# A change to a kernel

A Trainium2 kernel in raw Bass. Each change is traced through the code before it is run; then its result is given, and at the end why.

## The inputs

From the reference program:

~~~python
kernel_name = 'mk_seq_preln_d1_jaxref_r4_a0181b'
_drawn_inputs = setup_inputs
def setup_inputs(seed: int=0):
    np.random.seed(seed)
    _w = jnp.asarray
    def _L0_attn_setup():
        import jax, jax.numpy as jnp
        import numpy as np
        import math
        D_MODEL = 256
        NUM_HEADS = 16
        D_K = D_MODEL // NUM_HEADS
        THETA = 10000.0
        MAX_SEQ_LEN = 512
        B, S = (2, 512)
        def _trunc_normal(key, shape, std):
            x = jax.random.normal(key, shape, dtype=jnp.float32) * std
            return jnp.clip(x, -3.0 * std, 3.0 * std)
        def _rope(x):
            seq_len, d_k = (x.shape[-2], x.shape[-1])
            freqs = 1.0 / THETA ** (jnp.arange(0, d_k, 2, dtype=jnp.float32) / d_k)
            angles = jnp.arange(seq_len, dtype=jnp.float32)[:, None] * freqs[None, :]
            cos, sin = (jnp.cos(angles), jnp.sin(angles))
            x_even, x_odd = (x[..., 0::2], x[..., 1::2])
            x_even_rot = x_even * cos - x_odd * sin
            x_odd_rot = x_even * sin + x_odd * cos
            out = jnp.stack([x_even_rot, x_odd_rot], axis=-1)
            return out.reshape(x.shape)
        key = jax.random.key(seed)
        kx, kq, kk, kv, ko = jax.random.split(key, 5)
        std = math.sqrt(2.0 / (D_MODEL + D_MODEL))
        return {'x': jax.random.normal(kx, (B, S, D_MODEL), dtype=jnp.float32), 'Wq': _trunc_normal(kq, (D_MODEL, D_MODEL), std), 'Wk': _trunc_normal(kk, (D_MODEL, D_MODEL), std), 'Wv': _trunc_normal(kv, (D_MODEL, D_MODEL), std), 'Wo': _trunc_normal(ko, (D_MODEL, D_MODEL), std)}
    _L0_attn_in = _L0_attn_setup()
    def _L0_ffn_setup():
        import jax, jax.numpy as jnp
        import numpy as np
        B, S, D = (4, 512, 256)
        N_EXPERTS, EXPERT_SIZE = (16, 64)
        WIDTH = N_EXPERTS * EXPERT_SIZE
        key = jax.random.key(seed)
        k_x, k_w1, k_w2, k_g = jax.random.split(key, 4)
        x = jax.random.normal(k_x, (B, S, D), dtype=jnp.float32)
        w1 = jax.random.normal(k_w1, (D, WIDTH), dtype=jnp.float32) / np.sqrt(D).astype(np.float32)
        b1 = jnp.zeros((WIDTH,), dtype=jnp.float32)
        w2 = jax.random.normal(k_w2, (WIDTH, D), dtype=jnp.float32) / np.sqrt(WIDTH).astype(np.float32)
        b2 = jnp.zeros((D,), dtype=jnp.float32)
        return {'x': x, 'w1': w1, 'b1': b1, 'w2': w2, 'b2': b2}
    _L0_ffn_in = _L0_ffn_setup()
    _d = {'L0_attn_x': _L0_attn_in['x'], 'L0_attn_Wq': _L0_attn_in['Wq'], 'L0_attn_Wk': _L0_attn_in['Wk'], 'L0_attn_Wv': _L0_attn_in['Wv'], 'L0_attn_Wo': _L0_attn_in['Wo'], 'L0_ffn_w1': _L0_ffn_in['w1'], 'L0_ffn_b1': _L0_ffn_in['b1'], 'L0_ffn_w2': _L0_ffn_in['w2'], 'L0_ffn_b2': _L0_ffn_in['b2']}
    _x0 = _d['L0_attn_x']
    _d['L0_attn_x'] = jax.random.normal(jax.random.fold_in(jax.random.key(seed), 1), (4, 2048, 256), dtype=_x0.dtype)
    del _x0
    return _d
def setup_inputs(seed=0):
    import zlib
    import numpy as np
    out = dict(_drawn_inputs(seed))
    spreads = {'L0_ffn_b1': (0.0, 0.1), 'L0_ffn_b2': (0.0, 0.1)}
    factors = {}
    for name, (base, spread) in spreads.items():
        noise = np.random.default_rng([zlib.crc32(name.encode()), seed]).standard_normal(out[name].shape)
        drawn = base * np.exp(spread * noise) if base else spread * noise
        out[name] = jnp.asarray(drawn.astype(out[name].dtype))
    for name, factor in factors.items():
        out[name] = (out[name] * factor).astype(out[name].dtype)
    return out
~~~

## The kernel

This version passes the check below. Parts that the changes do not touch are left out, as marked.

~~~python
from contextlib import ExitStack
import numpy as np
import concourse.bass as bass
from concourse import mybir
ALU = mybir.AluOpType
ACT = mybir.ActivationFunctionType
AX = mybir.AxisListType
F32 = mybir.dt.float32
F16 = mybir.dt.float16
P = 128
B, S, D, H, F = 4, 2048, 256, 16, 1024
DK = D // H
CH = 512
NC = S // CH
TPC = CH // P
NCHUNK = B * NC
KD = D // P
KF = F // P
G = 4
NG = H // G
GC = G * DK
NIT = B * NG
EPS = 1e-5
SX = 64.0
SH = 16.0
SQK = SX * SX
ROLE_ROWS = 3 * DK
MAXROW = ROLE_ROWS
HROWS = 64
MROWS = 32
NP = G // 2
STEPS = [(c, kb) for c in range(NC) for kb in range(TPC * (c + 1))]
NS = len(STEPS)
CHUNK_END = [max(s for s in range(NS) if STEPS[s][0] == c) for c in range(NC)]
CHUNK_START = [min(s for s in range(NS) if STEPS[s][0] == c) for c in range(NC)]
HALF_STEP = CHUNK_END[NC // 2 - 1] + 1
PAIRS = NP * NS
NDIAG = NC * TPC
MASKED = -1e30
def is_diagonal(s):
    c, kb = STEPS[s]
    return kb >= TPC * c
def diagonals(s):
    return sum(is_diagonal(t) for t in range(s))
def terms(a_hi, a_lo, b_hi, b_lo):
    return ((a_hi, b_hi), (a_hi, b_lo), (a_lo, b_hi))
def load_m(sp, ops, qk_d, i, p):
    for j in range(G):
        rows = slice(MROWS * j, MROWS * j + DK)
        for qk, dst in ((0, ops.mq[rows, p]), (1, ops.mk[rows, p])):
            src = qk_d[bass.ds(i, 1), 0, qk, DK * j:DK * (j + 1), :].rearrange("a r t -> (a r) t")
            sp.dma_start(dst, src).then_inc(ops.m_in[p], 16)
def load_a(sp, ops, qk_d, i, p):
    for qk, roles in ((0, (0, 1, 0)), (1, (0, 0, 1))):
        for r, hl in enumerate(roles):
            for jj in range(2):
                rows = slice(HROWS * jj + DK * r, HROWS * jj + DK * (r + 1))
                dst = (ops.ak if qk else ops.aq)[rows, p]
                src = qk_d[bass.ds(i, 1), hl, qk].rearrange("a (jp jj r) t -> (a jj) r jp t", jj=2, r=DK)
                sp.dma_start(dst, src[jj]).then_inc(ops.a_in[p], 16)
def load_x(sp, ops, x, n, p):
    sp.dma_start(ops.xin[:, p], x[bass.ds(n * CH, CH), :].rearrange("(t p) d -> p t d", p=P)).then_inc(ops.x_in[p], 16)
def load_att(sp, ops, att_d, b, cc, p):
    for dst, hl in ((ops.att_hi, 0), (ops.att_lo, 1)):
        for g in range(NG):
            src = att_d[hl, bass.ds(NG * b + g, 1), :, cc * CH:(cc + 1) * CH].rearrange(
                "a (j r) t -> (a j) r t", r=2 * DK)[:, 0:DK, :]
            sp.dma_start(dst[GC * (g % 2):GC * (g % 2 + 1), p, g // 2, :], src).then_inc(ops.att_in[p], 16)
class Operands:
    def __init__(self, nc, ctx):
        self.mq = ctx.enter_context(nc.sbuf_tensor("mq", [P, 2, S], F16))
        self.mk = ctx.enter_context(nc.sbuf_tensor("mk", [P, 2, S], F16))
        self.aq = ctx.enter_context(nc.sbuf_tensor("aq", [P, 2, NP, S], F16))
        self.ak = ctx.enter_context(nc.sbuf_tensor("ak", [P, 2, NP, S], F16))
        self.ident = ctx.enter_context(nc.sbuf_tensor("ident_sb", [P, P], F32))
        self.mask = ctx.enter_context(nc.sbuf_tensor("mask_sb", [P, CH], F32))
        self.const_in = ctx.enter_context(nc.semaphore("const_in"))
        self.xin = ctx.enter_context(nc.sbuf_tensor("xin3", [P, 2, TPC, D], F32))
        self.att_hi = ctx.enter_context(nc.sbuf_tensor("att_hi", [P, 2, KD, CH], F16))
        self.att_lo = ctx.enter_context(nc.sbuf_tensor("att_lo", [P, 2, KD, CH], F16))
        self.x_in = [ctx.enter_context(nc.semaphore(f"x_in{p}")) for p in range(2)]
        self.att_in = [ctx.enter_context(nc.semaphore(f"att_in{p}")) for p in range(2)]
        self.m_in = [ctx.enter_context(nc.semaphore(f"m_in{p}")) for p in range(2)]
        self.a_in = [ctx.enter_context(nc.semaphore(f"a_in{p}")) for p in range(2)]
def stage1(nc, x, w_qkv, cos_d, sin_d, ident_d, mask_d, qk_d, v_d, ops):
    with ExitStack() as ctx:
        def sb(name, shape, dt):
            return ctx.enter_context(nc.sbuf_tensor(name, shape, dt))
        def sem(name):
            return ctx.enter_context(nc.semaphore(name))
        NW = 3 * D
# ... lines 92 to 111 left out
        ps = ctx.enter_context(nc.psum_tensor("s1_ps", [P, 8, CH], F32))
        XT_BANK, QK_BANK, V_BANK = 0, 2, 6
# ... lines 114 to 128 left out
        MANY = NC + 1
# ... lines 130 to 184 left out
        def _(pe):
            def transposes(n, p):
                pe.wait_ge(xn_done, n + 1)
                if not isinstance(n, int) or n > 0:
                    pe.wait_ge(xlo_done, n)
                for k in range(KD):
                    for t in range(TPC):
                        last = nc.tensor.transpose(ps[:, XT_BANK + k, t * P:(t + 1) * P],
                                                   xn[:, p, t, k * P:(k + 1) * P], ops.ident[:])
                last.then_inc(xt_ready, 1)
            def project_qk(n, p, g):
                pe.wait_ge(rot_read, NG * n + g + 1)
                mm = [(w, xt, k) for w, xt in terms(w_hi, w_lo, xt_hi, xt_lo) for k in range(KD)]
                for q, (w, xt, k) in enumerate(mm):
                    last = nc.tensor.matmul(ps[:, QK_BANK + g], w[:, k, 2 * GC * g:2 * GC * (g + 1)], xt[:, p, k],
                                            start=q == 0, stop=q == len(mm) - 1)
                last.then_inc(qk_ready, 1)
            def project_v(n, p):
                for pair in range(2):
                    pe.wait_ge(v_copied, 2 * n + pair + 1)
                    for t in range(2):
                        mm = [(xt, w, k) for xt, w in terms(xt_hi, xt_lo, w_hi, w_lo) for k in range(KD)]
                        for q, (xt, w, k) in enumerate(mm):
                            tt = 2 * pair + t
                            last = nc.tensor.matmul(ps[:, V_BANK + pair, t * D:(t + 1) * D],
                                                    xt[:, p, k, tt * P:(tt + 1) * P], w[:, k, 2 * D:3 * D],
                                                    start=q == 0, stop=q == len(mm) - 1)
                    last.then_inc(v_ready, 1)
            def step(n, cc, b, first, left):
                p = cc % 2
                pe.wait_ge(xlo_done, n + 1)
                project_qk(n, p, 0)
                project_qk(n, p, 1)
                if left > 1:
                    transposes(n + 1, 1 - p)
                project_qk(n, p, 2)
                project_qk(n, p, 3)
                project_v(n, p)
            pe.wait_ge(ident_in, 16)
            transposes(0, 0)
            pe.wait_ge(w_done, 1)
            steps(step, pe)
# ... lines 227 to 297 left out
        def _(pool):
            nc.gpsimd.memset(vst[:], 1.0 / SX).then_inc(v_preset, 1)
            for buffer in (ops.mq, ops.mk, ops.aq):
                nc.gpsimd.memset(buffer[:].bitcast(F32), 0.0).then_inc(ops_preset, 1)
            pool.wait_ge(trig_in, 32)
            with pool.Fori(0, B) as b:
                for cc in range(NC):
                    for g in range(NG):
                        u = NG * (NC * b + cc) + g
                        tok = slice(cc * CH, (cc + 1) * CH)
                        pool.wait_ge(rot_read, u + 1 + NG)
                        nc.gpsimd.tensor_tensor(rot_b[:, g], rot_b[:, g], sin[:, tok], ALU.mult).then_inc(rotsin_done, 1)
                        pool.wait_ge(rotsin_done, u + 1)
                        nc.gpsimd.tensor_tensor(rot_a[:, g], rot_a[:, g], rot_b[:, g], ALU.add).then_inc(rot_done, 1)
        @block.scalar
        def _(act):
# ... lines 314 to 339 left out
            def stage_v(n, pair):
                act.wait_ge(v_ready, 2 * n + pair + 1)
                act.wait_ge(v_out[pair], 16 * (n + 1))
                nc.scalar.activation(vst[:, pair, :, :, 0:DK],
                                     ps[:, V_BANK + pair].rearrange("p (t h e) -> p t h e", t=2, e=DK),
                                     ACT.Copy, scale=1.0 / SQK).then_inc(v_copied, 1)
            def step(n, cc, b, first, left):
                p = cc % 2
                if not first:
# ... lines 349 to 363 left out
            for n in range(2):
# ... lines 365 to 367 left out
                if n == 0:
                    act.wait_ge(w_in, 16)
                    nc.scalar.activation(w_hi[:], w_f[:], ACT.Copy, scale=SX).then_inc(whi_done, 1)
                    hi_xt(0, 0)
            act.wait_ge(v_preset, 1)
# ... lines 373 to 377 left out
def stage2(nc, x, qk_d, v_d, att_d, weight_ds, weights, ops):
    with ExitStack() as ctx:
        def sb(name, shape, dt):
            return ctx.enter_context(nc.sbuf_tensor(name, shape, dt))
        def sem(name):
            return ctx.enter_context(nc.semaphore(name))
        ident, mask = ops.ident, ops.mask
        mq, mk, aq, ak, m_in, a_in = ops.mq, ops.mk, ops.aq, ops.ak, ops.m_in, ops.a_in
        v = sb("s2_v", [P, 2, S // P, G, 2 * DK], F32)
        part = sb("s2_part", [P, 2, G, 8, NC], F32)
        qmax = sb("s2_qmax", [P, 2, G * 8], F32)
        nrow = sb("s2_nrow", [G * 8, 2, P], F16)
        prob = sb("s2_prob", [P, 2, G, CH], F32)
# ... lines 391 to 398 left out
        ps = ctx.enter_context(nc.psum_tensor("s2_ps", [P, 8, CH], F32))
        M_BANK, NM, S_BANK, SB, O_BANK = 0, 2, 4, 3, 7
        A_DMAS = 2 * 3 * 2
        part_preset = sem("s2_part_preset")
        v_in = [sem(f"s2_v_in{p}") for p in range(2)]
        m_ready, m_read = sem("s2_m_ready"), sem("s2_m_read")
# ... lines 405 to 408 left out
        s_ready, p_done, mask_done = sem("s2_s_ready"), sem("s2_p_done"), sem("s2_mask_done")
        pv_done, o_copied = sem("s2_pv_done"), sem("s2_o_copied")
# ... lines 411 to 413 left out
        M_BEFORE, M_ITER = PAIRS + 1, PAIRS + 2
        ROWS2_STEP, ROWS1_STEP = CHUNK_START[1] + 1, HALF_STEP + 1
        TURN_STEP = [CHUNK_START[2] + 2, CHUNK_START[2] + 5, CHUNK_START[3] + 3, CHUNK_START[1] + 1]
        BACK, SPLIT = 2, 4
        LATE = NC - 1
        ST = G * NS
        def m_use(i, s, pair):
            return M_BEFORE + i * M_ITER + NP * s + pair + (s > ROWS2_STEP) + (s > ROWS1_STEP)
        def rows_use(i, half):
            s = (ROWS1_STEP, ROWS2_STEP)[half]
            return M_BEFORE + i * M_ITER + NP * (s + 1) + (half == 0)
        assert 2 * M_ITER % NM == 0
        def bank_of(p, local):
            return M_BANK + 2 * ((M_BEFORE + p * M_ITER + local) % NM)
        def m_bank(p, s, pair):
            return bank_of(p, NP * s + pair + (s > ROWS2_STEP) + (s > ROWS1_STEP))
        def rows_bank(p, half):
            s = (ROWS1_STEP, ROWS2_STEP)[half]
            return bank_of(p, NP * (s + 1) + (half == 0))
        def second_rows_use(i, last):
            return M_BEFORE + i * M_ITER if last else rows_use(i, 1)
        def second_rows_bank(p, last):
            return bank_of(p, 0) if last else rows_bank(p, 1)
        def s_bank(s, j):
            return S_BANK + (G * s + j) % SB
        def read_before(i, s, j):
            u = G * s + j
            last_in_bank = u - SB if u >= SB else max(t for t in range(ST) if t % SB == u) - ST
            return ST * i + last_in_bank + 1
        def qtile(s):
            c, kb = STEPS[s]
            if is_diagonal(s):
                return TPC * (c + 1) - 1 - (kb - TPC * c), c
            return TPC * c + kb // c, kb % c
        block = ctx.enter_context(nc.Block())
        @block.sync
        def _(sp):
# ... lines 451 to 453 left out
            def rows(i, p, half, use):
                sp.wait_ge(m_read, NM + use + 1)
                for j in range(G):
                    row = HROWS * (j % 2) + MAXROW
                    sp.dma_start(aq[row:row + 1, p, j // 2, half * S // 2:(half + 1) * S // 2],
                                 nrow[8 * j:8 * j + 8, half, :]).then_inc(rows_in[half], 16)
            def store(i, c):
                sp.wait_ge(ylo_done, NC * i + c + 1 + 2)
                for hl, src in ((1, y_lo), (0, y_hi)):
                    dst = att_d[hl, bass.ds(i, 1), :, c * CH:(c + 1) * CH].rearrange("a p t -> (a p) t")
                    sp.dma_start(dst, src[:, c % 2]).then_inc(y_out[c % 2], 16)
            def iteration(i, p, first=False, last=False, load2=True):
                if load2:
                    sp.wait_ge(m_ready, M_BEFORE + i * M_ITER)
                    load_m(sp, ops, qk_d, i + 2, p)
                rows(i, p, 1, second_rows_use(i, last))
                if not first:
                    store(i - 1, NC - 1)
                if not last:
                    if not first:
                        sp.wait_ge(pv_done, NS * i + 2)
                    load_a(sp, ops, qk_d, i + 1, 1 - p)
                    load_v(i + 1, 1 - p)
                store(i, 0)
                if not last:
                    rows(i + 1, 1 - p, 0, rows_use(i, 0))
                if last:
                    for q in range(2):
                        sp.wait_ge(y_out[q], 32 * NG * NC // 2)
                    for n in range(2):
                        load_x(sp, ops, x, n, n)
                        load_att(sp, ops, att_d, 0, n, n)
                store(i, 1)
                store(i, 2)
            load_v(0, 0)
            for dst, src in zip(w_f, weight_ds):
                sp.dma_start(dst[:], src.rearrange("(k p) n -> p k n", p=P)).then_inc(w_in, 16)
            rows(0, 0, 0, M_BEFORE - 1)
            iteration(0, 0, first=True)
# ... lines 493 to 499 left out
            for p in range(2):
                sp.wait_ge(y_out[p], 16 * 2 * NIT * NC // 2)
        @block.tensor
        def _(pe):
            def max_pair(p, s, pair, use, bank):
                qt, kc = qtile(s)
                w = min(CH, (qt + 1) * P - kc * CH)
                pe.wait_ge(m_read, use + 1)
                for jj in range(2):
                    row = MROWS * (2 * pair + jj)
                    last = nc.tensor.matmul(ps[:, bank + jj, 0:w], mq[row:row + MROWS, p, qt * P:(qt + 1) * P],
                                            mk[row:row + MROWS, p, kc * CH:kc * CH + w], start=True, stop=True)
                last.then_inc(m_ready, 1)
            def max_rows(half, use, bank, qmax_count):
                pe.wait_ge(qmax_done, qmax_count)
                pe.wait_ge(m_read, use + 1)
                nc.tensor.transpose(ps[0:G * 8, bank, 0:P], qmax[:, half, :], ident[:]).then_inc(m_ready, 1)
            def score_tile(i, p, s, j):
                c, kb = STEPS[s]
                q0 = max(0, kb - TPC * c) * P
                pe.wait_ge(p_done, G + read_before(i, s, j))
                rows = slice(HROWS * (j % 2), HROWS * (j % 2 + 1))
                nc.tensor.matmul(ps[:, s_bank(s, j), q0:CH], ak[rows, p, j // 2, kb * P:(kb + 1) * P],
                                 aq[rows, p, j // 2, c * CH + q0:(c + 1) * CH], start=True, stop=True
                                 ).then_inc(s_ready, 1)
            def pv_step(i, p, s):
                c, kb = STEPS[s]
                q0 = max(0, kb - TPC * c) * P
                if kb == 0:
                    pe.wait_ge(o_copied, NC * i + c)
                if is_diagonal(s):
                    pe.wait_ge(mask_done, G * (NDIAG * i + diagonals(s) + 1))
                else:
                    pe.wait_ge(p_done, ST * i + G * s + G + G)
                for j in range(G):
                    last = nc.tensor.matmul(ps[32 * j:32 * j + 32, O_BANK, q0:CH], v[:, p, kb, j, :],
                                            prob[:, s % 2, j, q0:CH], start=kb == 0, stop=kb == TPC * (c + 1) - 1)
                last.then_inc(pv_done, 1)
            def iteration(i, p, use, first=False, last=False):
                pe.wait_ge(a_in[p], A_DMAS * 16 * (use + 1))
                pe.wait_ge(v_in[p], 16 * (use + 1))
                pe.wait_ge(rows_in[0], 16 * G * (i + 1))
                for s in range(NS):
                    if s == HALF_STEP:
                        pe.wait_ge(rows_in[1], 16 * G * (i + 1))
                    if not last:
                        if s == 0:
                            pe.wait_ge(m_in[1 - p], 128 * (use + (1 if p else 0) + 1))
                        max_pair(1 - p, s, 0, m_use(i, s, 0), m_bank(p, s, 0))
                    for j in range(SB):
                        score_tile(i, p, s, j)
                    if s > 0:
                        pv_step(i, p, s - 1)
                    elif not first:
                        pv_step(i - 1, 1 - p, NS - 1)
                    score_tile(i, p, s, G - 1)
                    if not last:
                        max_pair(1 - p, s, 1, m_use(i, s, 1), m_bank(p, s, 1))
                    if s == ROWS2_STEP:
                        max_rows(1, second_rows_use(i, last), second_rows_bank(p, last),
                                 2 * i + 2)
                    if s == ROWS1_STEP and not last:
                        max_rows(0, rows_use(i, 0), rows_bank(p, 0), 2 * i + 3)
            pe.wait_ge(m_in[0], 128)
            for s in range(NS):
                for pair in range(NP):
                    use = NP * s + pair + (s > ROWS1_STEP)
                    max_pair(0, s, pair, use, M_BANK + 2 * (use % NM))
                if s == ROWS1_STEP:
                    use = NP * (s + 1)
                    max_rows(0, use, M_BANK + 2 * (use % NM), 1)
            iteration(0, 0, 0, first=True)
# ... lines 572 to 575 left out
            pv_step(NIT - 1, 1, NS - 1)
        @block.vector
        def _(dve):
            def max_of_pair(s, pair, use, bank):
                qt, kc = qtile(s)
                w = min(CH, (qt + 1) * P - kc * CH)
                dve.wait_ge(m_ready, use + 1)
                if kc < qt // TPC:
                    nc.vector.tensor_reduce(part[:, qt // 8, 2 * pair:2 * pair + 2, qt % 8, kc], ps[:, bank:bank + 2, 0:w],
                                            AX.X, ALU.max).then_inc(m_read, 1)
                    return
                for jj in range(2):
                    dve.sem_inc(masking, 1)
                    last = nc.vector.tensor_tensor_reduce(
                        out=ps[:, bank + jj, 0:w], in0=ps[:, bank + jj, 0:w], in1=mask[:, CH - w:CH], scale=1.0,
                        scalar=MASKED, op0=ALU.add, op1=ALU.max,
                        accum_out=part[:, qt // 8, 2 * pair + jj, qt % 8, kc:kc + 1])
                last.then_inc(m_read, 1)
            def max_of_half(half, read):
                dve.wait_ge(m_read, read)
                nc.vector.tensor_reduce(qmax[:, half, :], part[:, half].rearrange("p j q k -> p (j q) k"), AX.X, ALU.max
                                        ).then_inc(qmax_done, 1)
            def rows_out(i, half, use, bank):
                dve.wait_ge(m_ready, use + 1)
                dve.wait_ge(rows_in[half], 16 * G * i)
                nc.vector.tensor_scalar(nrow[:, half, :], ps[0:G * 8, bank, 0:P], -1.0 / SQK, None, ALU.mult
                                        ).then_inc(m_read, 1)
            def turn(i, c):
                dve.wait_ge(o_copied, NC * i + c + 1)
                nc.vector.transpose(ot[:, c % 2].rearrange("p b r -> p (b r)"), o_sb[:, c % 2]).then_inc(ot_done, 1)
            def invert_sums(i, c):
                dve.wait_ge(ot_done, NC * i + c + 1)
                nc.vector.reciprocal(rsum[:, c % 2, :], ot[:, c % 2, :, DK]).then_inc(rsum_done, 1)
            def turn_back(i, c):
                dve.wait_ge(yt_done, NC * i + c + 1)
                nc.vector.transpose(y_sb[:, c % 2], yt[:, c % 2].rearrange("p b r -> p (b r)")).then_inc(y_done, 1)
            def iteration(i, p, first=False, last=False):
                for s in range(NS):
                    for pair in range(NP):
                        if not last:
                            max_of_pair(s, pair, m_use(i, s, pair), m_bank(p, s, pair))
                        if pair == 0:
                            for c in range(NC):
                                if s == TURN_STEP[c] + 1 and not (first and c == LATE):
                                    invert_sums(i - (c == LATE), c)
                    if s == ROWS2_STEP - 1:
                        max_of_half(1, NM + M_BEFORE + i * M_ITER)
                    if s == ROWS2_STEP:
                        rows_out(i, 1, second_rows_use(i, last), second_rows_bank(p, last))
                    if s == HALF_STEP and not last:
                        max_of_half(0, NM + m_use(i, HALF_STEP, 0))
                    if s == ROWS1_STEP and not last:
                        rows_out(i + 1, 0, rows_use(i, 0), rows_bank(p, 0))
                    for c in range(NC):
                        if first and c == LATE:
                            continue
                        if s == TURN_STEP[c]:
                            turn(i - (c == LATE), c)
                        if s == TURN_STEP[c] + BACK:
                            turn_back(i - (c == LATE), c)
            dve.sem_inc(m_read, NM)
            nc.vector.memset(part[:], -3e38).then_inc(part_preset, 1)
            dve.wait_ge(ops.const_in, 16)
            dve.wait_ge(part_preset, 1)
            for s in range(NS):
                for pair in range(NP):
                    use = NP * s + pair + (s > ROWS1_STEP)
                    max_of_pair(s, pair, use, M_BANK + 2 * (use % NM))
                if s == HALF_STEP:
                    max_of_half(0, NM + NP * HALF_STEP)
                if s == ROWS1_STEP:
                    use = NP * (s + 1)
                    rows_out(0, 0, use, M_BANK + 2 * (use % NM))
            iteration(0, 0, first=True)
            for u in range(NIT // 2 - 1):
                iteration(2 * u + 1, 1)
                iteration(2 * u + 2, 0)
            iteration(NIT - 1, 1, last=True)
# ... lines 654 to 657 left out
        def _(act):
            def copy_o(i, c):
                act.wait_ge(pv_done, NS * i + CHUNK_END[c] + 1 + 2)
                act.wait_ge(ylo_done, NC * i + c + 1)
                nc.scalar.copy(o_sb[:, c % 2], ps[:, O_BANK]).then_inc(o_copied, 1)
            def y_split(i, c):
                act.wait_ge(y_done, NC * i + c + 1)
                act.wait_ge(y_out[c % 2], 32 * (2 * i + c // 2))
                nc.scalar.copy(y_hi[:, c % 2], y_sb[:, c % 2]).then_inc(yhi_done, 1)
            def iteration(i, first=False):
                for s in range(NS):
                    c, kb = STEPS[s]
                    q0 = max(0, kb - TPC * c) * P
                    act.wait_ge(pv_done, NS * i + s + 1)
                    for j in range(G):
                        act.wait_ge(s_ready, ST * i + G * s + j + 1)
                        nc.scalar.activation(prob[:, s % 2, j, q0:CH], ps[:, s_bank(s, j), q0:CH], ACT.Exp,
                                             scale=1.0 / (SQK * DK ** 0.5)).then_inc(p_done, 1)
                    if s == 0 and not first:
                        copy_o(i - 1, NC - 1)
                    for cc in range(NC):
                        if cc != LATE and s == CHUNK_END[cc] + 1:
                            copy_o(i, cc)
                        if s == TURN_STEP[cc] + SPLIT and not (first and cc == LATE):
                            y_split(i - (cc == LATE), cc)
            act.sem_inc(p_done, G)
            iteration(0, first=True)
            for u in range(NIT // 2 - 1):
                iteration(2 * u + 1)
                iteration(2 * u + 2)
            iteration(NIT - 1)
            copy_o(NIT - 1, NC - 1)
            y_split(NIT - 1, NC - 1)
        @block.gpsimd
        def _(pool):
            pool.sem_inc(pv_done, 2)
            pool.sem_inc(ylo_done, 2)
            def mask_step(i, s):
                c, kb = STEPS[s]
                q0 = (kb - TPC * c) * P
                for j in range(G):
                    block = prob[:, s % 2, j, q0:q0 + P]
                    pool.wait_ge(p_done, ST * i + G * s + j + 1 + G)
                    pool.sem_inc(selecting, 1)
                    nc.gpsimd.affine_select(out=block, in_=block, compare_op=ALU.is_ge, fill=0.0, base=0,
                                            pattern=[[1, P]], channel_multiplier=-1).then_inc(mask_done, 1)
            def divide(i, c):
                pool.wait_ge(rsum_done, NC * i + c + 1)
                nc.gpsimd.tensor_tensor(yt[:, c % 2], ot[:, c % 2],
                                        rsum[:, c % 2, :].unsqueeze(2).to_broadcast([P, CH // 32, 32]), ALU.mult
                                        ).then_inc(yt_done, 1)
            def y_split(i, c):
                pool.wait_ge(yhi_done, NC * i + c + 1)
                nc.gpsimd.tensor_tensor(y_lo[:, c % 2], y_sb[:, c % 2], y_hi[:, c % 2], ALU.subtract).then_inc(ylo_done, 1)
            def iteration(i, first=False):
                for s in range(NS):
                    if is_diagonal(s):
                        mask_step(i, s)
                    for c in range(NC):
                        if first and c == LATE:
                            continue
                        if s == TURN_STEP[c] + 1:
                            divide(i - (c == LATE), c)
                        if s == TURN_STEP[c] + SPLIT:
                            y_split(i - (c == LATE), c)
            pool.wait_ge(w_in, 16 * len(w_f))
            for q, (f, (hi, lo)) in enumerate(zip(w_f, weights)):
                flat = "p k n -> p (k n)"
                f, hi, lo = f[:].rearrange(flat), hi[:].rearrange(flat), lo[:].rearrange(flat)
                nc.gpsimd.tensor_scalar(f, f, SX, None, ALU.mult).then_inc(w_scaled, 1)
                pool.wait_ge(w_scaled, q + 1)
                nc.gpsimd.tensor_copy(hi, f).then_inc(whi_done, 1)
                pool.wait_ge(whi_done, q + 1)
                nc.gpsimd.tensor_tensor(lo, f, hi, ALU.subtract).then_inc(w_done, 1)
            iteration(0, first=True)
            for i in range(1, NIT):
                iteration(i)
            divide(NIT - 1, NC - 1)
            y_split(NIT - 1, NC - 1)
def stage3(nc, x, att_d, weights, b1, b2, out, ops):
    with ExitStack() as ctx:
        def sb(name, shape, dt):
            return ctx.enter_context(nc.sbuf_tensor(name, shape, dt))
        def sem(name):
            return ctx.enter_context(nc.semaphore(name))
# ... lines 743 to 747 left out
        ident, xin, att_hi, att_lo, x_in, att_in = ops.ident, ops.xin, ops.att_hi, ops.att_lo, ops.x_in, ops.att_in
# ... lines 749 to 759 left out
        ps = ctx.enter_context(nc.psum_tensor("s3_ps", [P, 8, CH], F32))
        A_BANK, XT_BANK, H_BANK, Y_BANK = 0, 2, 4, 6
# ... lines 762 to 769 left out
        NPAIR = NCHUNK // 2
        block = ctx.enter_context(nc.Block())
        @block.sync
        def _(sp):
            def step(b, cc, last):
                n, p = NC * b + cc, cc % 2
                if not (last and cc >= NC - 2):
                    sp.wait_ge(x2_done, 2 * (n + 1) + 2)
                    load_x(sp, ops, x, n + 2, p)
                    if cc + 2 < NC:
                        load_att(sp, ops, att_d, b, cc + 2, p)
                    else:
                        load_att(sp, ops, att_d, b + 1, cc + 2 - NC, p)
                for pair in range(2):
                    sp.wait_ge(y_done, 2 * n + pair + 1 + 2)
                    sp.dma_start(out[bass.ds(n * CH + pair * 2 * P, 2 * P), :].rearrange("(t p) d -> p t d", p=P),
                                 y[:, p, 2 * pair:2 * pair + 2]).then_inc(y_out[p], 16)
            sp.dma_start(b1_in[:], b1).then_inc(w_in, 16)
            sp.dma_start(b2_all[:], b2.rearrange("(a d) -> a d", a=1).to_broadcast([P, D])).then_inc(w_in, 16)
            with sp.Fori(0, B - 1) as b:
                for cc in range(NC):
                    step(b, cc, False)
            for cc in range(NC):
                step(B - 1, cc, True)
            for p in range(2):
                sp.wait_ge(y_out[p], 32 * (NPAIR + 1))
# ... lines 796 to 929 left out
        def _(act):
            def std_of(n, p):
                act.wait_ge(mv_done, n + 1)
                nc.scalar.activation(std[:, p, :], mv[:, p, :, 1], ACT.Sqrt, bias=eps[:], scale=1.0 / SX ** 2
                                     ).then_inc(std_done, 1)
            def hi_xt(n, p):
                act.wait_ge(xt_ready, n + 1)
                for k in range(KD):
                    last = nc.scalar.copy(xt_hi[:, p, k], ps[:, XT_BANK + k])
                last.then_inc(xhi_done, 1)
            def relu(n, f):
                act.wait_ge(h_ready, KF * n + f + 1)
                act.wait_ge(hlo_done, KF * n + f + 1)
                nc.scalar.activation(h_f[:, f % 2], ps[:, H_BANK + f % 2], ACT.Relu, bias=b1_s[:, f:f + 1],
                                     scale=SH / SQK).then_inc(h_done, 1)
            def step(n, p, last=False):
                for f in range(KF):
                    relu(n, f)
                if not last:
                    std_of(n + 1, 1 - p)
                    hi_xt(n + 1, 1 - p)
            act.sem_inc(h_done, 2)
            act.wait_ge(preset, 2)
            std_of(0, 0)
            hi_xt(0, 0)
            with act.Fori(0, NPAIR - 1) as u:
                step(2 * u, 0)
                step(2 * u + 1, 1)
            step(NCHUNK - 2, 0)
            step(NCHUNK - 1, 1, last=True)
        @block.gpsimd
        def _(pool):
            def add_b2(n, p):
                pool.wait_ge(x2_done, 2 * (n + 1) + 2)
                if not isinstance(n, int) or n > 1:
                    pool.wait_ge(y_done, 2 * n)
                for t in range(TPC):
                    last = nc.gpsimd.tensor_tensor(x2b[:, p, t], x2[:, p, t], b2_all[:], ALU.add)
                last.then_inc(x2b_done, 1)
            pool.wait_ge(w_in, 32)
            add_b2(0, 0)
            add_b2(1, 1)
            with pool.Fori(1, NPAIR) as u:
                add_b2(2 * u, 0)
                add_b2(2 * u + 1, 1)
def layer(nc, x, wqkv, wo, w1, b1, w2, b2, cos_d, sin_d, ident_d, mask_d, out):
    qk_d = nc.dram_tensor("qk_scratch", (NIT, 2, 2, GC, S), F16, kind="Internal").ap()
    v_d = nc.dram_tensor("v_scratch", (P, S // P, NIT, G * 2 * DK), F32, kind="Internal").ap()
    att_d = nc.dram_tensor("att_scratch", (2, NIT, P, S), F16, kind="Internal").ap()
    with ExitStack() as ctx:
        weights = [[ctx.enter_context(nc.sbuf_tensor(f"{name}_{part}", [P, k, n], F16)) for part in ("hi", "lo")]
# ... lines 981 to 993 left out
    mask = np.concatenate([np.zeros((P, CH - P)), np.where(r[None, :] > r[:, None], MASKED, 0.0)], axis=1)
    return {"cos": cos, "sin": sin, "ident": np.eye(P, dtype=np.float32), "mask": mask.astype(np.float32)}
def kernel(L0_attn_x, L0_attn_Wq, L0_attn_Wk, L0_attn_Wv, L0_attn_Wo, L0_ffn_w1, L0_ffn_b1, L0_ffn_w2, L0_ffn_b2):
# ... lines 997 to 999 left out
    cols = []
# ... lines 1001 to 1012 left out
    args = [nc.dram_tensor(name, a.shape, mybir.dt.from_np(a.dtype), kind="ExternalInput").ap()
            for name, a in arrays.items()]
    out = nc.dram_tensor("out", (B * S, D), F32, kind="ExternalOutput").ap()
# ... lines 1016 to 1019 left out
~~~

## The check

Each version is built for the chip and then run in the instruction-level simulator with its race detector on. The run must end, and the outputs must be finite and agree with the reference within bounds. A version can fail by a data race, a semaphore race, a deadlock, NaN or inf, wrong values, a read of memory that it has not written, or a refusal by the build. The simulator fills memory that was never written with NaN and refuses most reads of bytes that still belong to an earlier tile.

## Change 1, to the kernel above

~~~diff
--- before.py
+++ after.py
@@ -27,14 +27,13 @@
 ROLE_ROWS = 3 * DK
 MAXROW = ROLE_ROWS
 HROWS = 64
-MROWS = 32
 NP = G // 2
 STEPS = [(c, kb) for c in range(NC) for kb in range(TPC * (c + 1))]
 NS = len(STEPS)
 CHUNK_END = [max(s for s in range(NS) if STEPS[s][0] == c) for c in range(NC)]
 CHUNK_START = [min(s for s in range(NS) if STEPS[s][0] == c) for c in range(NC)]
 HALF_STEP = CHUNK_END[NC // 2 - 1] + 1
-PAIRS = NP * NS
+UNITS = G * NS
 NDIAG = NC * TPC
 MASKED = -1e30
 def is_diagonal(s):
@@ -46,8 +45,8 @@
     return ((a_hi, b_hi), (a_hi, b_lo), (a_lo, b_hi))
 def load_m(sp, ops, qk_d, i, p):
     for j in range(G):
-        rows = slice(MROWS * j, MROWS * j + DK)
-        for qk, dst in ((0, ops.mq[rows, p]), (1, ops.mk[rows, p])):
+        rows = slice(HROWS * (j % 2), HROWS * (j % 2) + DK)
+        for qk, dst in ((0, ops.mq[rows, p, j // 2]), (1, ops.mk[rows, p, j // 2])):
             src = qk_d[bass.ds(i, 1), 0, qk, DK * j:DK * (j + 1), :].rearrange("a r t -> (a r) t")
             sp.dma_start(dst, src).then_inc(ops.m_in[p], 16)
 def load_a(sp, ops, qk_d, i, p):
@@ -68,8 +67,8 @@
             sp.dma_start(dst[GC * (g % 2):GC * (g % 2 + 1), p, g // 2, :], src).then_inc(ops.att_in[p], 16)
 class Operands:
     def __init__(self, nc, ctx):
-        self.mq = ctx.enter_context(nc.sbuf_tensor("mq", [P, 2, S], F16))
-        self.mk = ctx.enter_context(nc.sbuf_tensor("mk", [P, 2, S], F16))
+        self.mq = ctx.enter_context(nc.sbuf_tensor("mq", [P, 2, NP, S], F16))
+        self.mk = ctx.enter_context(nc.sbuf_tensor("mk", [P, 2, NP, S], F16))
         self.aq = ctx.enter_context(nc.sbuf_tensor("aq", [P, 2, NP, S], F16))
         self.ak = ctx.enter_context(nc.sbuf_tensor("ak", [P, 2, NP, S], F16))
         self.ident = ctx.enter_context(nc.sbuf_tensor("ident_sb", [P, P], F32))
@@ -397,7 +396,7 @@
         y_lo = sb("s2_y_lo", [P, 2, CH], F16)
         w_f = [sb(f"s2_w{q}_f", hi.shape, F32) for q, (hi, lo) in enumerate(weights)]
         ps = ctx.enter_context(nc.psum_tensor("s2_ps", [P, 8, CH], F32))
-        M_BANK, NM, S_BANK, SB, O_BANK = 0, 2, 4, 3, 7
+        M_BANK, NM, S_BANK, SB, O_BANK = 0, 4, 4, 3, 7
         A_DMAS = 2 * 3 * 2
         part_preset = sem("s2_part_preset")
         v_in = [sem(f"s2_v_in{p}") for p in range(2)]
@@ -411,29 +410,26 @@
         ot_done, rsum_done, yt_done = sem("s2_ot_done"), sem("s2_rsum_done"), sem("s2_yt_done")
         y_done, yhi_done, ylo_done = sem("s2_y_done"), sem("s2_yhi_done"), sem("s2_ylo_done")
         y_out = [sem(f"s2_y_out{p}") for p in range(2)]
-        M_BEFORE, M_ITER = PAIRS + 1, PAIRS + 2
+        ROWS_TILES = 2
+        M_BEFORE, M_ITER = UNITS + ROWS_TILES, UNITS + 2 * ROWS_TILES
         ROWS2_STEP, ROWS1_STEP = CHUNK_START[1] + 1, HALF_STEP + 1
         TURN_STEP = [CHUNK_START[2] + 2, CHUNK_START[2] + 5, CHUNK_START[3] + 3, CHUNK_START[1] + 1]
         BACK, SPLIT = 2, 4
         LATE = NC - 1
         ST = G * NS
-        def m_use(i, s, pair):
-            return M_BEFORE + i * M_ITER + NP * s + pair + (s > ROWS2_STEP) + (s > ROWS1_STEP)
+        def rows_before(s):
+            return ROWS_TILES * ((s > ROWS2_STEP) + (s > ROWS1_STEP))
+        def m_use(i, s, j):
+            return M_BEFORE + i * M_ITER + G * s + j + rows_before(s)
         def rows_use(i, half):
             s = (ROWS1_STEP, ROWS2_STEP)[half]
-            return M_BEFORE + i * M_ITER + NP * (s + 1) + (half == 0)
-        assert 2 * M_ITER % NM == 0
-        def bank_of(p, local):
-            return M_BANK + 2 * ((M_BEFORE + p * M_ITER + local) % NM)
-        def m_bank(p, s, pair):
-            return bank_of(p, NP * s + pair + (s > ROWS2_STEP) + (s > ROWS1_STEP))
-        def rows_bank(p, half):
-            s = (ROWS1_STEP, ROWS2_STEP)[half]
-            return bank_of(p, NP * (s + 1) + (half == 0))
+            return M_BEFORE + i * M_ITER + G * (s + 1) + ROWS_TILES * (half == 0)
         def second_rows_use(i, last):
             return M_BEFORE + i * M_ITER if last else rows_use(i, 1)
-        def second_rows_bank(p, last):
-            return bank_of(p, 0) if last else rows_bank(p, 1)
+        def first_use(s, j):
+            return G * s + j + ROWS_TILES * (s > ROWS1_STEP)
+        def bank_of(use):
+            return M_BANK + use % NM
         def s_bank(s, j):
             return S_BANK + (G * s + j) % SB
         def read_before(i, s, j):
@@ -452,7 +448,7 @@
                 sp.dma_start(v[:, p].rearrange("p k j e -> p k (j e)"),
                              v_d[:, :, bass.ds(i, 1), :].rearrange("p k a n -> p k (a n)")).then_inc(v_in[p], 16)
             def rows(i, p, half, use):
-                sp.wait_ge(m_read, NM + use + 1)
+                sp.wait_ge(m_read, NM + use + ROWS_TILES)
                 for j in range(G):
                     row = HROWS * (j % 2) + MAXROW
                     sp.dma_start(aq[row:row + 1, p, j // 2, half * S // 2:(half + 1) * S // 2],
@@ -488,7 +484,7 @@
             load_v(0, 0)
             for dst, src in zip(w_f, weight_ds):
                 sp.dma_start(dst[:], src.rearrange("(k p) n -> p k n", p=P)).then_inc(w_in, 16)
-            rows(0, 0, 0, M_BEFORE - 1)
+            rows(0, 0, 0, first_use(ROWS1_STEP, G))
             iteration(0, 0, first=True)
             for i in range(1, NIT - 3, 2):
                 iteration(i, 1)
@@ -501,19 +497,22 @@
                 sp.wait_ge(y_out[p], 16 * 2 * NIT * NC // 2)
         @block.tensor
         def _(pe):
-            def max_pair(p, s, pair, use, bank):
+            def max_pair(p, s, pair, use):
                 qt, kc = qtile(s)
                 w = min(CH, (qt + 1) * P - kc * CH)
-                pe.wait_ge(m_read, use + 1)
                 for jj in range(2):
-                    row = MROWS * (2 * pair + jj)
-                    last = nc.tensor.matmul(ps[:, bank + jj, 0:w], mq[row:row + MROWS, p, qt * P:(qt + 1) * P],
-                                            mk[row:row + MROWS, p, kc * CH:kc * CH + w], start=True, stop=True)
-                last.then_inc(m_ready, 1)
-            def max_rows(half, use, bank, qmax_count):
+                    rows = slice(HROWS * jj, HROWS * (jj + 1))
+                    if is_diagonal(s):
+                        pe.wait_ge(m_read, use + jj + 1)
+                    elif jj == 0:
+                        pe.wait_ge(m_read, use + 2)
+                    nc.tensor.matmul(ps[:, bank_of(use + jj), 0:w], mq[rows, p, pair, qt * P:(qt + 1) * P],
+                                     mk[rows, p, pair, kc * CH:kc * CH + w], start=True, stop=True).then_inc(m_ready, 1)
+            def max_rows(half, use, qmax_count):
                 pe.wait_ge(qmax_done, qmax_count)
-                pe.wait_ge(m_read, use + 1)
-                nc.tensor.transpose(ps[0:G * 8, bank, 0:P], qmax[:, half, :], ident[:]).then_inc(m_ready, 1)
+                pe.wait_ge(m_read, use + ROWS_TILES)
+                nc.tensor.transpose(ps[0:G * 8, bank_of(use), 0:P], qmax[:, half, :], ident[:]
+                                    ).then_inc(m_ready, ROWS_TILES)
             def score_tile(i, p, s, j):
                 c, kb = STEPS[s]
                 q0 = max(0, kb - TPC * c) * P
@@ -522,84 +521,92 @@
                 nc.tensor.matmul(ps[:, s_bank(s, j), q0:CH], ak[rows, p, j // 2, kb * P:(kb + 1) * P],
                                  aq[rows, p, j // 2, c * CH + q0:(c + 1) * CH], start=True, stop=True
                                  ).then_inc(s_ready, 1)
-            def pv_step(i, p, s):
+            def pv_step(i, p, s, part):
                 c, kb = STEPS[s]
                 q0 = max(0, kb - TPC * c) * P
-                if kb == 0:
-                    pe.wait_ge(o_copied, NC * i + c)
-                if is_diagonal(s):
-                    pe.wait_ge(mask_done, G * (NDIAG * i + diagonals(s) + 1))
-                else:
-                    pe.wait_ge(p_done, ST * i + G * s + G + G)
+                half = (CH - q0) // 2
+                if part == 0:
+                    if kb == 0:
+                        pe.wait_ge(o_copied, NC * i + c)
+                    if is_diagonal(s):
+                        pe.wait_ge(mask_done, G * (NDIAG * i + diagonals(s) + 1))
+                    else:
+                        pe.wait_ge(p_done, ST * i + G * s + G + G)
+                cols = slice(q0 + half * part, q0 + half * (part + 1))
                 for j in range(G):
-                    last = nc.tensor.matmul(ps[32 * j:32 * j + 32, O_BANK, q0:CH], v[:, p, kb, j, :],
-                                            prob[:, s % 2, j, q0:CH], start=kb == 0, stop=kb == TPC * (c + 1) - 1)
-                last.then_inc(pv_done, 1)
-            def iteration(i, p, use, first=False, last=False):
+                    last = nc.tensor.matmul(ps[32 * j:32 * j + 32, O_BANK, cols], v[:, p, kb, j, :],
+                                            prob[:, s % 2, j, cols], start=kb == 0 and part == 0,
+                                            stop=kb == TPC * (c + 1) - 1 and part == 1)
+                if part == 1:
+                    last.then_inc(pv_done, 1)
+            def value_step(i, p, s, part):
+                if s > 0:
+                    pv_step(i, p, s - 1, part)
+                elif i > 0:
+                    pv_step(i - 1, 1 - p, NS - 1, part)
+            def iteration(i, p, use, last=False):
                 pe.wait_ge(a_in[p], A_DMAS * 16 * (use + 1))
                 pe.wait_ge(v_in[p], 16 * (use + 1))
                 pe.wait_ge(rows_in[0], 16 * G * (i + 1))
                 for s in range(NS):
                     if s == HALF_STEP:
                         pe.wait_ge(rows_in[1], 16 * G * (i + 1))
+                    score_tile(i, p, s, 0)
+                    score_tile(i, p, s, 1)
                     if not last:
                         if s == 0:
                             pe.wait_ge(m_in[1 - p], 128 * (use + (1 if p else 0) + 1))
-                        max_pair(1 - p, s, 0, m_use(i, s, 0), m_bank(p, s, 0))
-                    for j in range(SB):
-                        score_tile(i, p, s, j)
-                    if s > 0:
-                        pv_step(i, p, s - 1)
-                    elif not first:
-                        pv_step(i - 1, 1 - p, NS - 1)
-                    score_tile(i, p, s, G - 1)
+                        max_pair(1 - p, s, 0, m_use(i, s, 0))
+                    score_tile(i, p, s, 2)
+                    value_step(i, p, s, 0)
+                    score_tile(i, p, s, 3)
                     if not last:
-                        max_pair(1 - p, s, 1, m_use(i, s, 1), m_bank(p, s, 1))
+                        max_pair(1 - p, s, 1, m_use(i, s, 2))
+                    value_step(i, p, s, 1)
                     if s == ROWS2_STEP:
-                        max_rows(1, second_rows_use(i, last), second_rows_bank(p, last),
-                                 2 * i + 2)
+                        max_rows(1, second_rows_use(i, last), 2 * i + 2)
                     if s == ROWS1_STEP and not last:
-                        max_rows(0, rows_use(i, 0), rows_bank(p, 0), 2 * i + 3)
+                        max_rows(0, rows_use(i, 0), 2 * i + 3)
             pe.wait_ge(m_in[0], 128)
             for s in range(NS):
                 for pair in range(NP):
-                    use = NP * s + pair + (s > ROWS1_STEP)
-                    max_pair(0, s, pair, use, M_BANK + 2 * (use % NM))
+                    max_pair(0, s, pair, first_use(s, 2 * pair))
                 if s == ROWS1_STEP:
-                    use = NP * (s + 1)
-                    max_rows(0, use, M_BANK + 2 * (use % NM), 1)
-            iteration(0, 0, 0, first=True)
+                    max_rows(0, G * (s + 1), 1)
+            iteration(0, 0, 0)
             for u in range(NIT // 2 - 1):
                 iteration(2 * u + 1, 1, u)
                 iteration(2 * u + 2, 0, u + 1)
             iteration(NIT - 1, 1, NIT // 2 - 1, last=True)
-            pv_step(NIT - 1, 1, NS - 1)
+            pv_step(NIT - 1, 1, NS - 1, 0)
+            pv_step(NIT - 1, 1, NS - 1, 1)
         @block.vector
         def _(dve):
-            def max_of_pair(s, pair, use, bank):
+            def max_of_step(s, pair, use):
                 qt, kc = qtile(s)
                 w = min(CH, (qt + 1) * P - kc * CH)
-                dve.wait_ge(m_ready, use + 1)
-                if kc < qt // TPC:
-                    nc.vector.tensor_reduce(part[:, qt // 8, 2 * pair:2 * pair + 2, qt % 8, kc], ps[:, bank:bank + 2, 0:w],
-                                            AX.X, ALU.max).then_inc(m_read, 1)
+                if not is_diagonal(s):
+                    dve.wait_ge(m_ready, use + 2)
+                    nc.vector.tensor_reduce(part[:, qt // 8, 2 * pair:2 * pair + 2, qt % 8, kc],
+                                            ps[:, bank_of(use):bank_of(use) + 2, 0:w], AX.X, ALU.max).then_inc(m_read, 2)
                     return
                 for jj in range(2):
+                    bank = bank_of(use + jj)
+                    dve.wait_ge(m_ready, use + jj + 1)
                     dve.sem_inc(masking, 1)
-                    last = nc.vector.tensor_tensor_reduce(
-                        out=ps[:, bank + jj, 0:w], in0=ps[:, bank + jj, 0:w], in1=mask[:, CH - w:CH], scale=1.0,
+                    nc.vector.tensor_tensor_reduce(
+                        out=ps[:, bank, 0:w], in0=ps[:, bank, 0:w], in1=mask[:, CH - w:CH], scale=1.0,
                         scalar=MASKED, op0=ALU.add, op1=ALU.max,
-                        accum_out=part[:, qt // 8, 2 * pair + jj, qt % 8, kc:kc + 1])
-                last.then_inc(m_read, 1)
+                        accum_out=part[:, qt // 8, 2 * pair + jj, qt % 8, kc:kc + 1]).then_inc(m_read, 1)
             def max_of_half(half, read):
                 dve.wait_ge(m_read, read)
                 nc.vector.tensor_reduce(qmax[:, half, :], part[:, half].rearrange("p j q k -> p (j q) k"), AX.X, ALU.max
                                         ).then_inc(qmax_done, 1)
-            def rows_out(i, half, use, bank):
-                dve.wait_ge(m_ready, use + 1)
+            def rows_out(i, half, use):
+                dve.wait_ge(m_ready, use + ROWS_TILES)
                 dve.wait_ge(rows_in[half], 16 * G * i)
-                nc.vector.tensor_scalar(nrow[:, half, :], ps[0:G * 8, bank, 0:P], -1.0 / SQK, None, ALU.mult
-                                        ).then_inc(m_read, 1)
+                nc.vector.tensor_scalar(nrow[:, half, :], ps[0:G * 8, bank_of(use), 0:P], -1.0 / SQK, None, ALU.mult
+                                        ).then_inc(m_read, ROWS_TILES)
             def turn(i, c):
                 dve.wait_ge(o_copied, NC * i + c + 1)
                 nc.vector.transpose(ot[:, c % 2].rearrange("p b r -> p (b r)"), o_sb[:, c % 2]).then_inc(ot_done, 1)
@@ -609,11 +616,11 @@
             def turn_back(i, c):
                 dve.wait_ge(yt_done, NC * i + c + 1)
                 nc.vector.transpose(y_sb[:, c % 2], yt[:, c % 2].rearrange("p b r -> p (b r)")).then_inc(y_done, 1)
-            def iteration(i, p, first=False, last=False):
+            def iteration(i, first=False, last=False):
                 for s in range(NS):
                     for pair in range(NP):
                         if not last:
-                            max_of_pair(s, pair, m_use(i, s, pair), m_bank(p, s, pair))
+                            max_of_step(s, pair, m_use(i, s, 2 * pair))
                         if pair == 0:
                             for c in range(NC):
                                 if s == TURN_STEP[c] + 1 and not (first and c == LATE):
@@ -621,11 +628,11 @@
                     if s == ROWS2_STEP - 1:
                         max_of_half(1, NM + M_BEFORE + i * M_ITER)
                     if s == ROWS2_STEP:
-                        rows_out(i, 1, second_rows_use(i, last), second_rows_bank(p, last))
+                        rows_out(i, 1, second_rows_use(i, last))
                     if s == HALF_STEP and not last:
                         max_of_half(0, NM + m_use(i, HALF_STEP, 0))
                     if s == ROWS1_STEP and not last:
-                        rows_out(i + 1, 0, rows_use(i, 0), rows_bank(p, 0))
+                        rows_out(i + 1, 0, rows_use(i, 0))
                     for c in range(NC):
                         if first and c == LATE:
                             continue
@@ -639,18 +646,13 @@
             dve.wait_ge(part_preset, 1)
             for s in range(NS):
                 for pair in range(NP):
-                    use = NP * s + pair + (s > ROWS1_STEP)
-                    max_of_pair(s, pair, use, M_BANK + 2 * (use % NM))
+                    max_of_step(s, pair, first_use(s, 2 * pair))
                 if s == HALF_STEP:
-                    max_of_half(0, NM + NP * HALF_STEP)
+                    max_of_half(0, NM + G * HALF_STEP)
                 if s == ROWS1_STEP:
-                    use = NP * (s + 1)
-                    rows_out(0, 0, use, M_BANK + 2 * (use % NM))
-            iteration(0, 0, first=True)
-            for u in range(NIT // 2 - 1):
-                iteration(2 * u + 1, 1)
-                iteration(2 * u + 2, 0)
-            iteration(NIT - 1, 1, last=True)
+                    rows_out(0, 0, G * (s + 1))
+            for i in range(NIT):
+                iteration(i, first=i == 0, last=i == NIT - 1)
             turn(NIT - 1, LATE)
             invert_sums(NIT - 1, LATE)
             turn_back(NIT - 1, LATE)
~~~

### Trace

1. The diff, in order.
 - Constants: `MROWS` goes; `PAIRS` becomes `UNITS = G * NS`.
 - `load_m`, `Operands`: `mq`/`mk` grow to `[P, 2, NP, S]`; head j sits at rows 64*(j%2), slot j//2.
 - `NM` goes from 2 to 4, now single banks 0..3. `M_BEFORE`, `M_ITER`, `m_use`, `rows_use`, `first_use`, `bank_of` count in units, with a rows transpose taking two.
 - SP `rows`: waits for `NM + use + ROWS_TILES`; the first call takes `first_use(ROWS1_STEP, G)`.
 - PE: `max_pair` waits and signals per bank, `max_rows` adds 2, `pv_step` is split into column halves, and the order inside a step changes.
 - DVE: `max_of_step` and `rows_out` have new counts, with increments of 1 or 2.

2. Constants. NS = 4+8+12+16 = 40, UNITS = 160, M_BEFORE = 162, M_ITER = 164. CHUNK_START = 0, 4, 12, 24; ROWS2_STEP = 5, HALF_STEP = 12, ROWS1_STEP = 13. The prologue issues 160 max tiles plus one transpose worth 2, giving 162. An iteration adds 160 + 2 + 2 = 164. The last iteration issues only the half-1 transpose, at use 162 + 15*164. The totals agree.

3. Are the bytes of the enlarged `mq`/`mk` written before being read? A matmul reads rows 0:64 or 64:128 of slot `pair`. `load_m` writes 16 of those rows; the others come from `nc.gpsimd.memset(buffer[:].bitcast(F32), 0.0)`, which covers the whole buffer, both slots included. The ordering of preset and load is in left-out stage 1 lines, which the diff does not alter. Heads pair up: pair 0 has j=0,1 and pair 1 has j=2,3, matching `part[..., 2 * pair + jj, ...]`. DMA count: 4 heads * 2 * 16 = 128, equal to the `m_in` wait.

4. Space: each of the two grows from 8 to 16 KiB per partition. Operands then take 64 + 0.5 + 2 + 8 + 8 = 82.5 KiB, and stage 2's weights 18. Printed stage 2 buffers: v 16, prob 16, part 1, small ones under 1, w_f 18; the o/y buffers add about 20. That is near 172 KiB against about 208. Stages 1 and 3 have left-out allocations, so their totals cannot be formed.

5. Bank turnover. `m_read` starts at 4. Use u reuses the bank of u-4, whose read brings the count to 4 + (u-4) + 1 = u+1. A diagonal step waits `use + jj + 1`, which is exact. Otherwise `use + 2` covers use+1 as well. A transpose waits use+2, and its reader adds 2. Uses 0, 1, 2, 3 pass at once on the preset; use 4 needs 5, the first read.

6. Can `bank_of(use):bank_of(use) + 2` run past bank 3? Every pair use is 162 + 164i + 4s + 2*pair + an even number, or even in the prologue. So the bank is 0 or 2 and the slice is 0:2 or 2:4. Scores keep banks 4..6 and O bank 7. The two matmuls of a pair come from different row tiles, and they go to different banks, as the PSUM page of the Trainium skill requires.

7. DVE sides. A non-diagonal step waits `use + 2`, reads both banks and adds 2. A diagonal one waits `use + jj + 1` and adds 1 each. PE adds 1 per matmul. `not is_diagonal(s)` equals the old test: non-diagonal qt//4 = c with kc = kb % c < c; diagonal kc = c.

8. Half maxima. At s=4, `max_of_half(1, NM + M_BEFORE + i * M_ITER)` needs all earlier iterations' reads; steps 0..4 write only half 0 (qt < 8). At s=12 it needs 4 + 162 + 164i + 48 + 2, exactly the reads through step 11. In the prologue, 4 + 48. PE waits `qmax_done` at 1, then 2i+2 and 2i+3; DVE's order of production matches.

9. SP's first `rows`: use = 4*13 + 4 = 56, since 13 > 13 is false; DVE's `rows_out(0, 0, G * (s + 1))` uses 56, ending at 4 + 58. The wait is 4 + 56 + 2 = 62. It comes earlier than before; does anything depend on the old, later point? `load_m(2, 0)` has its own `m_ready` wait of 162, after every prologue matmul. `rows_out(1, 0)` waits `rows_in[0]` 64. Nothing is lost.
 Later calls: half 1 use is 162 + 164i + 24 before the last iteration, half 0 is 162 + 164i + 56 + 2. `m_use` adds 2 only for s > 5 and again for s > 13, so the numbering has no gap or overlap.

10. The split of PV. At kb=0, q0=0 and half=256. Part 0 with `start` clears the bits over the entire bank for quadrant j, then sets columns 0:256. Part 1 without `start` finds columns 256:512 clear and overwrites. The Trainium skill's PSUM page states this bank-wide clear and per-element overwrite, so stale O data is not added. Each quadrant j gets its own part 0 before part 1. At q0=384, half=64: 384:448 and 448:512. At q0=128, half=192. All widths divide evenly. Only score and max tiles in other banks come between. `stop` falls only in part 1; the PSUM page says it has no observable effect.

11. Do the dropped waits of part 1 matter? Part 0 waits on all four heads' prob columns, whole mask included, and on `o_copied`. `pv_done` is added after part 1, and ACT overwrites prob[s%2] only at `pv_done` >= 40i+s+1, meaning step s-2 is complete. Matmuls complete in program order per the TensorE page, so the last one's signal covers the rest.

12. Deadlock in the new order? Score (s,0) needs exp (s-1,1), (s,2) needs (s-1,3), (s,3) needs (s,0). Exp at s needs PV s-2, which ends PE step s-1. `copy_o` at CHUNK_END+1 needs PV part 1 in that same PE step; before it stand score 3 (needs exp (s,0), issued before the copy) and max pair 1 (needs DVE's step s-1). DVE's steps 3, 11 and 23 hold no wait on that copy: turns come at 5 (previous chunk 3), 14, 17, 27. PE step 5 pv(4) needs `copy_o(i,0)` from ACT step 4; `rows_out` at DVE step 5 waits on the end of that step, with no return edge. For step 0, `copy_o(i-1,3)` waits PV 39 in PE step 0; DVE's turn is at 5. The y chain at 5, 6, 7, 9 feeds `copy_o(i,1)` at 12. No cycle appears.

13. Is an increment of 2 on a compute instruction legal? The Trainium skill's overview lists "compute semaphores by 1", while DMAs take 16. Here `tensor_reduce`, `tensor_scalar` and the transpose use `then_inc(..., 2)`. In counting terms a single completion adds 2. Whether the builder refuses it is not shown by any printed assertion; this remains the main build risk, beside stage 1 and 3 space.

14. Final iteration: `value_step` uses integer i; the tail calls parts 0 and 1 of step 39. pv_done totals 40*16 + 2, and `copy_o(15,3)` waits 40*15 + 39 + 1 + 2 = 642, which is met.

15. Weighing: the riskiest new access is PV part 1 at kb=0 without `start`, closed by `start=kb == 0 and part == 0` on the same quadrant's bank. Bank counts, parities and rows numbering agree everywhere. The forecast is a pass, with a residual doubt over the increments of 2 and unseen space.

Verdict before the run: it passes the check (chance of passing: 83 in 100).

### Result

The version passed the check. It also gave the right result on a Trainium2 chip.

## Why change 1 passed

A near version deadlocked:

~~~text
DeadlockException: Deadlock detected!
simulate(): machine quiescent with 9 timeline(s) still parked — deadlock:
  Core 0: SP waits for DVE, DVE waits for PE, PE waits for SP.
  The program has branches, so an instruction said to be still to come may never run.
  Core 0: SP is stuck at I-2763 (DMACopy, kernel.py:454): s2_m_read (Sem148) is 166 and must be >= 167. DVE I-35659 (ISA, kernel.py:597) would add 1, but comes 2 instructions after I-19245, where DVE is stuck; 1710 more instructions would add to it.
[cut]
~~~

From that version to this one:

~~~diff
--- before.py
+++ after.py
@@ -485,5 +485,5 @@
             for dst, src in zip(w_f, weight_ds):
                 sp.dma_start(dst[:], src.rearrange("(k p) n -> p k n", p=P)).then_inc(w_in, 16)
-            rows(0, 0, 0, M_BEFORE - 1)
+            rows(0, 0, 0, first_use(ROWS1_STEP, G))
             iteration(0, 0, first=True)
             for i in range(1, NIT - 3, 2):
~~~

The fragile place is SP's first `rows` call, because each max tile and each rows transpose is now counted in new units. `rows` waits for `NM + use + ROWS_TILES`. With `first_use(ROWS1_STEP, G)` = 4*13 + 4 = 56, it waits for 62. DVE reaches exactly that: preset 4, 56 tile reads through step 13, then 2 from `rows_out(0, 0, G * (s + 1))`.

The near version kept `M_BEFORE - 1` = 161, so SP waited for 4 + 161 + 2 = 167. The whole prologue gives only 4 + 160 + 2 = 166, the value in the message. The 167th increment belongs to DVE's first diagonal read of iteration 0. That read needs a PE max tile, and PE stands before it at `pe.wait_ge(rows_in[0], 16 * G * (i + 1))`, which only SP's row DMAs can meet. Hence the message's cycle: SP on DVE, DVE on PE, PE on SP.

In the kernel before the change, the same argument was 80 and the wait 2 + 80 + 1 = 83, equal to the prologue's 2 + 81, because a rows transpose then counted 1.

The deciding rule comes from the code's counts and the message: a wait must be reachable by increments that do not depend on the waiter getting past that wait.

The trace in hindsight. Step 9 decided it: it computed use 56, DVE's end at 4 + 58 and SP's wait of 62, and checked that the earlier release loses no protection through `m_ready` 162 and `rows_in[0]` 64. It did not spell out the cycle through `pe.wait_ge(rows_in[0], ...)` that a larger wait would close.

The result settles step 13's doubt about compute increments of 2 (the build, simulator and chip run accepted them) and step 4's space doubt. Step 4's "about 20" for the o/y buffers and the stage 1 and 3 totals rested on left-out lines, as did step 3's ordering of preset and load.

To carry over. When a change alters how much a semaphore counts per tile, recompute each startup wait's target, and compare it with the increments available before the first one that depends on the waiter getting past that wait; an expression such as `M_BEFORE - 1` may fit only the old unit.
